# Softmax-weight transposes moved from the tensor engine to DMA transposes on the SP queue, with the fp16 high/low split taken before the transpose and the SP, PE, ACT and DVE schedules reordered

A Trainium2 kernel in raw Bass, reviewed for correctness before it was run.

## The reference

~~~python
import numpy as np
import jax
import jax.numpy as jnp
def _softmax(x, axis=-1):
    return jax.nn.softmax(x, axis=axis)
def _gelu(x):
    return jax.nn.gelu(x, approximate=True)
def _silu(x):
    return jax.nn.silu(x)
def _sigmoid(x):
    return jax.nn.sigmoid(x)
def _layernorm(x, axis=-1, eps=1e-05):
    m = jnp.mean(x, axis=axis, keepdims=True)
    v = jnp.var(x, axis=axis, keepdims=True)
    return (x - m) / jnp.sqrt(v + eps)
def _scatter_add(tgt, idx, src, axis=0):
    return tgt.at[idx].add(src)
def _segment_sum(src, seg, n):
    return jax.ops.segment_sum(src, seg, n)
kernel_name = 'mk_sandwich_d1_jaxref_r8_56838a'
def setup_inputs(seed: int=0):
    np.random.seed(seed)
    _w = jnp.asarray
    def _L0_attn_setup():
        import jax, jax.numpy as jnp
        import numpy as np
        key = jax.random.key(seed)
        k1, k2, k3 = jax.random.split(key, 3)
        N, S, D = (8, 256, 128)
        x = jax.random.normal(k1, (N, S, D), dtype=jnp.float32)
        std = np.sqrt(2.0 / D).astype(np.float32)
        w_lhs = jax.random.normal(k2, (1, 1, D), dtype=jnp.float32) * std
        w_rhs = jax.random.normal(k3, (1, 1, D), dtype=jnp.float32) * std
        return {'x': x, 'w_lhs': w_lhs, 'w_rhs': w_rhs}
    _L0_attn_in = _L0_attn_setup()
    def _L0_ffn_setup():
        import jax, jax.numpy as jnp
        import numpy as np
        D_IN, D_HID = (128, 512)
        def _ternary(key, shape):
            return jax.random.randint(key, shape, -1, 2).astype(jnp.float32)
        def _tlin(x, w, s):
            return jnp.einsum('bsi,oi->bso', x, w) * s
        key = jax.random.key(seed)
        ks = jax.random.split(key, 12)
        inv = lambda fan: 1.0 / np.sqrt(fan).astype(np.float32)
        return {'x': jax.random.normal(ks[0], (4, 256, D_IN), dtype=jnp.float32), 'w1_w': _ternary(ks[1], (D_HID, D_IN)), 'w1_s': jax.random.uniform(ks[2], (D_HID,), dtype=jnp.float32) * inv(D_IN), 'w2_w': _ternary(ks[3], (D_HID, D_IN)), 'w2_s': jax.random.uniform(ks[4], (D_HID,), dtype=jnp.float32) * inv(D_IN), 'h1_w': _ternary(ks[5], (D_HID, D_HID)), 'h1_s': jax.random.uniform(ks[6], (D_HID,), dtype=jnp.float32) * inv(D_HID), 'h2_w': _ternary(ks[7], (D_HID, D_HID)), 'h2_s': jax.random.uniform(ks[8], (D_HID,), dtype=jnp.float32) * inv(D_HID), 'w3_w': _ternary(ks[9], (D_IN, D_HID)), 'w3_s': jax.random.uniform(ks[10], (D_IN,), dtype=jnp.float32) * inv(D_HID)}
    _L0_ffn_in = _L0_ffn_setup()
    _d = {'L0_attn_x': _L0_attn_in['x'], 'L0_attn_w_lhs': _L0_attn_in['w_lhs'], 'L0_attn_w_rhs': _L0_attn_in['w_rhs'], 'L0_ffn_w1_w': _L0_ffn_in['w1_w'], 'L0_ffn_w1_s': _L0_ffn_in['w1_s'], 'L0_ffn_w2_w': _L0_ffn_in['w2_w'], 'L0_ffn_w2_s': _L0_ffn_in['w2_s'], 'L0_ffn_h1_w': _L0_ffn_in['h1_w'], 'L0_ffn_h1_s': _L0_ffn_in['h1_s'], 'L0_ffn_h2_w': _L0_ffn_in['h2_w'], 'L0_ffn_h2_s': _L0_ffn_in['h2_s'], 'L0_ffn_w3_w': _L0_ffn_in['w3_w'], 'L0_ffn_w3_s': _L0_ffn_in['w3_s']}
    _x0 = _d['L0_attn_x']
    _d['L0_attn_x'] = jax.random.normal(jax.random.fold_in(jax.random.key(seed), 1), (16, 512, 128), dtype=_x0.dtype)
    del _x0
    return _d
def reference(L0_attn_x, L0_attn_w_lhs, L0_attn_w_rhs, L0_ffn_w1_w, L0_ffn_w1_s, L0_ffn_w2_w, L0_ffn_w2_s, L0_ffn_h1_w, L0_ffn_h1_s, L0_ffn_h2_w, L0_ffn_h2_s, L0_ffn_w3_w, L0_ffn_w3_s):
    def _L0_attn_ref(x, w_lhs, w_rhs):
        import jax, jax.numpy as jnp
        import numpy as np
        lhs = x * w_lhs
        rhs = x * w_rhs
        scores = jnp.einsum('nsd,ntd->nst', lhs, rhs)
        attn = jax.nn.softmax(scores, axis=2)
        return jnp.einsum('nst,ntd->nsd', attn, x)
    def _L0_ffn_ref(x, w1_w, w1_s, w2_w, w2_s, h1_w, h1_s, h2_w, h2_s, w3_w, w3_s):
        import jax, jax.numpy as jnp
        import numpy as np
        D_IN, D_HID = (128, 512)
        def _ternary(key, shape):
            return jax.random.randint(key, shape, -1, 2).astype(jnp.float32)
        def _tlin(x, w, s):
            return jnp.einsum('bsi,oi->bso', x, w) * s
        h = jax.nn.silu(_tlin(x, w1_w, w1_s)) * _tlin(x, w2_w, w2_s)
        h = jax.nn.gelu(_tlin(h, h1_w, h1_s), approximate=False)
        h = jax.nn.gelu(_tlin(h, h2_w, h2_s), approximate=False)
        return _tlin(h, w3_w, w3_s)
    x = L0_attn_x
    x = x + _layernorm(_L0_attn_ref(_layernorm(x, axis=-1), L0_attn_w_lhs, L0_attn_w_rhs), axis=-1)
    x = x + _layernorm(_L0_ffn_ref(_layernorm(x, axis=-1), L0_ffn_w1_w, L0_ffn_w1_s, L0_ffn_w2_w, L0_ffn_w2_s, L0_ffn_h1_w, L0_ffn_h1_s, L0_ffn_h2_w, L0_ffn_h2_s, L0_ffn_w3_w, L0_ffn_w3_s), axis=-1)
    return x
_drawn_inputs = setup_inputs
def setup_inputs(seed=0):
    import zlib
    import numpy as np
    out = dict(_drawn_inputs(seed))
    spreads = {}
    factors = {}
    for name, (base, spread) in spreads.items():
        noise = np.random.default_rng([zlib.crc32(name.encode()), seed]).standard_normal(out[name].shape)
        drawn = base * np.exp(spread * noise) if base else spread * noise
        out[name] = jnp.asarray(drawn.astype(out[name].dtype))
    for name, factor in factors.items():
        out[name] = (out[name] * factor).astype(out[name].dtype)
    return out
~~~

## The kernel before

This version passed the check below.

Parts that the change does not touch are left out, as marked.

~~~python
from contextlib import ExitStack
import concourse.bass as bass
from concourse import mybir
def sandwich_kernel(
    nc: bass.Bass,
    x_dram: bass.AP,
    weights_dram: bass.AP,
    columns_dram: bass.AP,
    out_dram: bass.AP,
):
    f32, f32r, f16, i32 = mybir.dt.float32, mybir.dt.float32r, mybir.dt.float16, mybir.dt.int32
    ALU = mybir.AluOpType
    ACT = mybir.ActivationFunctionType
    AX = mybir.AxisListType
    N, S, D = x_dram.shape
    P = 128
    T = S // P
    K = (columns_dram.shape[1] - 3) // 4
    H = K * P
    W = weights_dram.shape[1]
    EPS = 1e-5
    W1, W2, W3 = 0, H, 2 * H
    H1, H2 = 3 * H, 3 * H + K * H
    WEIGHT_PARTS = [slice(W1, W3), slice(H1, (H1 + H2) // 2), slice((H1 + H2) // 2, H2),
                    slice(H2, (H2 + W) // 2), slice((H2 + W) // 2, W), slice(W3, H1)]
    S1, S2, SH1, SH2, S3, WL, WR = 0, K, 2 * K, 3 * K, 4 * K, 4 * K + 1, 4 * K + 2
    with ExitStack() as ctx:
        def sb(name, shape, dt):
            return ctx.enter_context(nc.sbuf_tensor(name, shape, dt))
        def ps(name):
            return ctx.enter_context(nc.psum_tensor(name, [P, S], f32))
        def sem(name):
            return ctx.enter_context(nc.semaphore(name))
# ... lines 34 to 57 left out
        aT_lo = sb("aT_lo", [P, S], f32r)
        x2T_hi = sb("x2T_hi", [P, S], f32r)
        x2T_lo = sb("x2T_lo", [P, S], f32r)
        neg_max = sb("neg_max", [P, T], f32)
        row_sum = sb("row_sum", [P, T], f32)
        exps = sb("exps", [P, T, S], f32)
        eT_hi = sb("eT_hi", [P, T, T, P], f16)
        eT_lo = sb("eT_lo", [P, T, T, P], f16)
        hA_hi, hB_hi, hC_hi = (sb(f"h{c}_hi", [P, K, S], f32r) for c in "ABC")
        hA_lo, hB_lo, hC_lo = (sb(f"h{c}_lo", [P, K, S], f32r) for c in "ABC")
        h_full = w_raw[:, 0:K * S].rearrange("p (k s) -> p k s", k=K)
        gate = w_raw[:, K * S:(K + 2) * S].rearrange("p (k s) -> p k s", k=2)
        yT = w_raw[:, (K + 2) * S:(K + 3) * S]
        ffn_base, y_out = (w_raw[:, n * S:(n + 1) * S].rearrange("p (t d) -> p t d", t=T) for n in (K + 3, K + 4))
        hid_bank = [ps(f"hid_bank{m}") for m in range(4)]
        score_bank = [ps(f"score_bank{m}") for m in range(2)]
        eT_bank = ps("eT_bank")
        mix_bank = ps("mix_bank")
        w3_bank = eT_bank
        xT_bank, x2T_bank = score_bank
        y_bank = mix_bank
        x_loaded = sem("x_loaded")
        x_res_loaded = sem("x_res_loaded")
        w_loaded = [sem(f"w_loaded{c}") for c in range(len(WEIGHT_PARTS))]
        columns_loaded = sem("columns_loaded")
        out_stored = sem("out_stored")
        x1_saved, x1_tail_loaded = sem("x1_saved"), sem("x1_tail_loaded")
        consts_zeroed = sem("consts_zeroed")
        consts_ready = sem("consts_ready")
        w_hi_ready, w_lo_ready = sem("w_hi_ready"), sem("w_lo_ready")
        lo_summed, lo_gathered, lo_known = sem("lo_summed"), sem("lo_gathered"), sem("lo_known")
        neg_wlr_ready = sem("neg_wlr_ready")
        xT_turned, x2T_turned, y_turned = sem("xT_turned"), sem("x2T_turned"), sem("y_turned")
        scores_done, eT_turned, pv_done = sem("scores_done"), sem("eT_turned"), sem("pv_done")
        gated_mm, h1_mm, h2_mm = sem("gated_mm"), sem("h1_mm"), sem("h2_mm")
        w3_mm = sem("w3_mm")
        xT_hi_ready = sem("xT_hi_ready")
        exp_done, eT_hi_ready = sem("exp_done"), sem("eT_hi_ready")
        gate_ready, gelu1_done, gelu2_done = sem("gate_ready"), sem("gelu1_done"), sem("gelu2_done")
        yT_ready, x2T_hi_ready = sem("yT_ready"), sem("x2T_hi_ready")
        max_ready, eT_lo_ready = sem("max_ready"), sem("eT_lo_ready")
        gated_done = sem("gated_done")
        hA_lo_ready, hB_lo_ready, hC_lo_ready = (sem(f"h{c}_lo_ready") for c in "ABC")
        xT_lo_ready = sem("xT_lo_ready")
        x2T_lo_ready, xn_lo_ready = sem("x2T_lo_ready"), sem("xn_lo_ready")
        x1_ready, y_ready = sem("x1_ready"), sem("y_ready")
        hA_hi_ready = sem("hA_hi_ready")
# ... lines 105 to 121 left out
        rs_eps = sb("rs_eps", [P, T], f32)
        def apart(eng):
            eng.sem_inc(waits_apart, 1)
        def wait_free(eng, semaphore, per, b, count):
# ... lines 126 to 145 left out
        def _(sp):
            def load_x(b):
                wait_free(sp, xn_ready, 1, b, 0)
                sp.dma_start(x_in[:, :, :], x_view(x_dram, b)).then_inc(x_loaded, 16)
            def load_x_res(a):
                wait_free(sp, att_base_ready, 1, a, 0)
                sp.dma_start(x_res[:, :, :], x_view(x_dram, a)).then_inc(x_res_loaded, 16)
            def save_x1(b):
                sp.wait_ge(x1_ready, b + 1)
                sp.dma_start(x1_all[:, b, :], x1[:, :, :].rearrange("p t d -> p (t d)")).then_inc(x1_saved, 16)
            def load_x1_tail(g):
                sp.wait_ge(x1_saved, g * 16 + 16)
                wait_free(sp, ffn_base_ready, 1, g, 0)
                sp.dma_start(x1_tail[:, :, :].rearrange("p t d -> p (t d)"), x1_all[:, g, :]).then_inc(x1_tail_loaded, 16)
            def store(g):
                sp.wait_ge(y_ready, g + 1)
                sp.dma_start(x_view(out_dram, g), y_out[:, :, :]).then_inc(out_stored, 16)
            def step(st):
                a, b, g = st.att, st.mid, st.tail
                if st.prep is not None:
                    load_x(st.prep)
                if g is not None:
                    load_x1_tail(g)
                    store(g)
                if b is not None:
                    save_x1(b)
                if a is not None:
                    load_x_res(a)
            def start():
                load_x_res(0)
                load_x(1)
                load_x(2)
                load_x_res(1)
                save_x1(0)
            def finish():
                load_x1_tail(N - 3)
                store(N - 3)
                load_x1_tail(N - 2)
                store(N - 2)
                save_x1(N - 1)
                load_x1_tail(N - 1)
                store(N - 1)
            def load_weights(c):
                part = WEIGHT_PARTS[c]
                sp.dma_start(w_raw[:, part], weights_dram[:, part]).then_inc(w_loaded[c], 16)
            load_x(0)
            sp.dma_start(columns[:, :], columns_dram).then_inc(columns_loaded, 16)
            for c in range(len(WEIGHT_PARTS)):
                load_weights(c)
            start()
            steps(sp, step)
            finish()
            sp.wait_ge(out_stored, 16 * N)
        @block.tensor
        def _(pe):
            def matmuls(out, pairs):
                for n, (lhs, rhs) in enumerate(pairs):
                    mm = nc.tensor.matmul(out, lhs, rhs, start=(n == 0), stop=(n == len(pairs) - 1))
                return mm
            def turn(bank, src, done):
                for t in range(T):
                    mm = nc.tensor.transpose(bank[:, t * P:(t + 1) * P], src[:, t * P:(t + 1) * P], ident[:, :])
                mm.then_inc(done, 1)
            def turn_x(b):
                pe.wait_ge(xn_ready, b + 1)
                wait_free(pe, exp_done, T, b, -1)
                turn(xT_bank, xn[:, :, :].rearrange("p t d -> p (t d)"), xT_turned)
            def scores(b, j):
                if j == 0:
                    pe.wait_ge(xT_lo_ready, b * 2 + 2)
                if j == 1:
                    wait_free(pe, x2T_lo_ready, 1, b, -1)
                wait_free(pe, exp_done, T, b, j - 1)
                rows = slice(j * P, (j + 1) * P)
                matmuls(score_bank[j % 2][:, :], [
                    (aT_hi[:, rows], xT_hi[:, :]), (aT_hi[:, rows], xT_lo[:, :]), (aT_lo[:, rows], xT_hi[:, :]),
                ]).then_inc(scores_done, 1)
            def turn_e(b, j):
                pe.wait_ge(exp_done, b * T + j + 1)
                if j == 0:
                    wait_free(pe, yT_ready, 1, b, -2)
                wait_free(pe, eT_lo_ready, T, b, j)
                turn(eT_bank, exps[:, j, :], eT_turned)
            def attend(b, j):
                if j == 0:
                    pe.wait_ge(xn_lo_ready, b + 1)
                    wait_free(pe, y_ready, 1, b, -2)
                    wait_free(pe, x1_ready, 1, b, 0)
                pe.wait_ge(eT_lo_ready, b * T + j + 1)
                pairs = []
                for t in range(T):
                    hi, lo = eT_hi[:, j, t, :], eT_lo[:, j, t, :]
                    pairs += [(hi, xn_hi[:, t, :]), (hi, xn_lo[:, t, :]), (lo, xn_hi[:, t, :])]
                matmuls(mix_bank[:, j * P:(j + 1) * P], pairs).then_inc(pv_done, 1)
            def turn_x2(b):
                pe.wait_ge(x2n_ready, b + 1)
                wait_free(pe, exp_done, T, b, 2 * T)
                wait_free(pe, x2T_lo_ready, 1, b, 0)
                turn(x2T_bank, x2n[:, :, :].rearrange("p t d -> p (t d)"), x2T_turned)
            def products(general, col, hi, lo):
                w = slice(col, col + P)
                pairs = [(w_hi[:, w], hi), (w_hi[:, w], lo)]
                return pairs + ([(w_lo[:, w], hi)] if general else [])
            def gated(general, b, m):
# ... lines 250 to 257 left out
                mm.then_inc(gated_mm, 1)
            def hidden(general, b, tiles, ks, w, hi, lo, lo_ready, bank_read, tiles_read, done):
                for m in tiles:
                    if 0 in ks:
# ... lines 262 to 273 left out
                       gated_done, lambda m: 3 + m // 2, h1_mm)
            def layer2(general, b, tiles, ks):
                hidden(general, b, tiles, ks, H2, hB_hi, hB_lo, hB_lo_ready,
                       gelu1_done, lambda m: m + 1, h2_mm)
            def layer3(general, b, ks):
                if 0 in ks:
                    wait_free(pe, eT_lo_ready, T, b, 3 * T)
                    wait_free(pe, yT_ready, 1, b, 0)
                for k in ks:
                    pe.wait_ge(hC_lo_ready, b * K + k + 1)
                    pairs = products(general, W3 + k * P, hC_hi[:, k, :], hC_lo[:, k, :])
                    for n, (lhs, rhs) in enumerate(pairs):
                        mm = nc.tensor.matmul(w3_bank[:, :], lhs, rhs, start=(k == 0 and n == 0),
                                              stop=(k == K - 1 and n == len(pairs) - 1))
                if K - 1 in ks:
                    mm.then_inc(w3_mm, 1)
            def turn_y(b):
                pe.wait_ge(yT_ready, b + 1)
                wait_free(pe, x1_ready, 1, b, 3)
                wait_free(pe, y_ready, 1, b, 0)
                turn(y_bank, yT, y_turned)
            def gather_lo():
                pe.wait_ge(lo_summed, len(WEIGHT_PARTS))
                nc.tensor.matmul(hid_bank[0][:, 0:len(WEIGHT_PARTS)], ones[:, :], lo_sum[:, :], start=True,
                                 stop=True).then_inc(lo_gathered, 1)
            def start():
                turn_x(0)
                scores(0, 0)
                scores(0, 1)
                turn_e(0, 0)
                scores(0, 2)
                scores(0, 3)
                turn_e(0, 1)
                turn_e(0, 2)
                turn_x(1)
                attend(0, 0)
                turn_e(0, 3)
                attend(0, 1)
                attend(0, 2)
                attend(0, 3)
                scores(1, 0)
                scores(1, 1)
                turn_e(1, 0)
                scores(1, 2)
                scores(1, 3)
                turn_e(1, 1)
                attend(1, 0)
                turn_e(1, 2)
                turn_x(2)
                attend(1, 1)
                turn_e(1, 3)
                turn_x2(0)
                gather_lo()
                attend(1, 2)
                attend(1, 3)
            def main(general):
                def step(st):
                    a, f, g = st.att, st.ffn, st.tail
                    if f is not None:
                        gated(general, f, 0)
# ... lines 334 to 355 left out
                    if a is not None:
                        scores(a, 2)
                    if f is not None:
                        layer1(general, f, (0,), (1,))
                    if a is not None:
                        scores(a, 3)
                        turn_e(a, 0)
                    if f is not None:
                        layer1(general, f, (1, 2), (1,))
                        layer1(general, f, (0,), (2,))
                        layer1(general, f, (3,), (1,))
                        layer1(general, f, (1,), (2,))
                        layer1(general, f, (0,), (3,))
                        layer1(general, f, (2,), (2,))
                    if g is not None:
                        turn_y(g)
                    if f is not None:
                        layer1(general, f, (1,), (3,))
                        layer1(general, f, (3,), (2,))
                        layer1(general, f, (2,), (3,))
                    if a is not None:
                        turn_e(a, 1)
                    if f is not None:
                        layer1(general, f, (3,), (3,))
                        layer2(general, f, (0,), (0,))
                    if st.prep is not None:
                        turn_x(st.prep)
                    if f is not None:
                        layer2(general, f, (1,), (0,))
                        layer2(general, f, (0,), (1,))
                        layer2(general, f, (2,), (0,))
                        layer2(general, f, (1,), (1,))
                        layer2(general, f, (0,), (2,))
                        layer2(general, f, (2,), (1,))
                        layer2(general, f, (3,), (0,))
                    if a is not None:
                        turn_e(a, 2)
                    if f is not None:
                        layer2(general, f, (3,), (1,))
                        layer2(general, f, (0,), (3,))
                        layer2(general, f, (1, 2), (2,))
                        layer2(general, f, (1,), (3,))
                        layer2(general, f, (3,), (2,))
                        layer2(general, f, (2,), (3,))
                    if a is not None:
                        attend(a, 0)
                        turn_e(a, 3)
                    if st.mid is not None:
                        turn_x2(st.mid)
                    if a is not None:
                        attend(a, 1)
                    if f is not None:
                        layer2(general, f, (3,), (3,))
                    if a is not None:
                        attend(a, 2)
                        attend(a, 3)
                def finish():
                    gated(general, N - 2, 0)
# ... lines 414 to 490 left out
        def _(act):
            def high_xT(b):
                act.wait_ge(xT_turned, b + 1)
                wait_free(act, scores_done, T, b, 0)
                nc.scalar.copy(xT_hi[:, :], xT_bank[:, :]).then_inc(xT_hi_ready, 1)
            def high_aT(b):
                nc.scalar.mul(aT_hi[:, :], xT_bank[:, :], neg_wlr[:, 0:1]).then_inc(xT_hi_ready, 1)
            def softmax(b, j):
                act.wait_ge(max_ready, b * T + j + 1)
                wait_free(act, eT_turned, T, b, j + 1 - T)
                if j == 0:
                    wait_free(act, rs_chain, 2, b, -1)
                nc.scalar.activation(exps[:, j, :], score_bank[j % 2][:, :], ACT.Exp, bias=neg_max[:, j:j + 1],
                                     scale=-1.0, accum_out=row_sum[:, j:j + 1]).then_inc(exp_done, 1)
            def high_e(b, j):
                act.wait_ge(eT_turned, b * T + j + 1)
                wait_free(act, pv_done, T, b, j + 1 - T)
                nc.scalar.copy(eT_hi[:, j, :, :].rearrange("p t s -> p (t s)"), eT_bank[:, :]).then_inc(eT_hi_ready, 1)
            def silu(b, m):
                if m == 0:
                    nc.scalar.activation(table_loader[:, :], columns[:, 0:1], ACT.Silu)
                act.wait_ge(gated_mm, b * K + m + 1)
                wait_free(act, gated_done, K, b, m - 1)
                nc.scalar.activation(gate[:, m % 2, :], hid_bank[2 * (m % 2)][:, :], ACT.Silu,
                                     scale=columns[:, S1 + m:S1 + m + 1]).then_inc(gate_ready, 1)
            def gelu(b, m, mm, col, last_lo, hi, hi_used, per, count, done):
                act.wait_ge(mm, b * K + m + 1)
                act.wait_ge(last_lo, b * K + m + 1)
                if m == 0:
                    wait_free(act, hi_used, per, b, count)
                scale = columns[:, col + m:col + m + 1]
                nc.scalar.activation(h_full[:, m, :], hid_bank[m][:, :], ACT.Gelu, scale=scale)
                nc.scalar.activation(hi[:, m, :], hid_bank[m][:, :], ACT.Gelu, scale=scale).then_inc(done, 1)
            def gelu1(b, m):
                gelu(b, m, h1_mm, SH1, hA_lo_ready, hB_hi, h2_mm, K, 0, gelu1_done)
            def gelu2(b, m):
                gelu(b, m, h2_mm, SH2, hB_lo_ready, hC_hi, w3_mm, 1, 0, gelu2_done)
            def scale_y(b):
                act.wait_ge(w3_mm, b + 1)
                wait_free(act, y_turned, 1, b, 0)
                nc.scalar.mul(yT[:, :], w3_bank[:, :], columns[:, S3:S3 + 1]).then_inc(yT_ready, 1)
            def high_x2T(b):
                act.wait_ge(x2T_turned, b + 1)
                wait_free(act, gated_mm, K, b, 0)
                nc.scalar.copy(x2T_hi[:, :], x2T_bank[:, :]).then_inc(x2T_hi_ready, 1)
            def high_weights(c):
                part = WEIGHT_PARTS[c]
                act.wait_ge(w_loaded[c], 16)
                nc.scalar.copy(w_hi[:, part], w_raw[:, part]).then_inc(w_hi_ready, 1)
            def sum_lo(c):
                part = WEIGHT_PARTS[c]
                act.wait_ge(w_lo_ready, c + 1)
                nc.scalar.activation(w_raw[:, part], w_lo[:, part].bitcast(f32), ACT.Abs,
                                     accum_out=lo_sum[:, c:c + 1]).then_inc(lo_summed, 1)
            def step(st):
# ... lines 546 to 551 left out
                if a is not None:
                    softmax(a, 0)
                    softmax(a, 1)
                if g is not None:
                    scale_y(g)
                if a is not None:
                    softmax(a, 2)
                    high_e(a, 0)
                    softmax(a, 3)
                if f is not None:
                    gelu1(f, 0)
                    gelu1(f, 1)
                    gelu1(f, 2)
                if a is not None:
                    high_e(a, 1)
                if f is not None:
                    gelu1(f, 3)
                if st.prep is not None:
                    high_xT(st.prep)
                    high_aT(st.prep)
                if a is not None:
                    high_e(a, 2)
                if f is not None:
                    gelu2(f, 0)
                    gelu2(f, 1)
                    gelu2(f, 2)
                if a is not None:
                    high_e(a, 3)
                if b is not None:
                    high_x2T(b)
                if f is not None:
                    gelu2(f, 3)
            def start():
                high_weights(0)
                high_weights(1)
                sum_lo(0)
                high_xT(0)
                high_aT(0)
                high_weights(2)
                high_weights(3)
                softmax(0, 0)
                softmax(0, 1)
                high_e(0, 0)
                high_e(0, 1)
                softmax(0, 2)
                softmax(0, 3)
                high_e(0, 2)
                high_xT(1)
                high_aT(1)
                high_e(0, 3)
                high_weights(4)
                high_weights(5)
                sum_lo(1)
                sum_lo(2)
                sum_lo(3)
                sum_lo(4)
                sum_lo(5)
                softmax(1, 0)
                softmax(1, 1)
                high_e(1, 0)
                high_e(1, 1)
                softmax(1, 2)
                softmax(1, 3)
                high_e(1, 2)
                high_xT(2)
                high_aT(2)
                high_e(1, 3)
                high_x2T(0)
            def finish():
                silu(N - 2, 0)
                silu(N - 2, 1)
                silu(N - 2, 2)
                silu(N - 2, 3)
# ... lines 625 to 647 left out
                scale_y(N - 1)
            act.wait_ge(columns_loaded, 16)
            act.wait_ge(neg_wlr_ready, 1)
            start()
            steps(act, step)
            finish()
        @block.vector
        def _(dve):
            def minus(out, a, b):
                return nc.vector.tensor_tensor(out, a, b, ALU.subtract)
            def statistics(norm, tile):
# ... lines 659 to 661 left out
            def aggregate(norm, b):
                dve.wait_ge(norm.stats_done, b + 1)
                apart(dve)
                for t in range(T):
                    op = nc.vector.bn_aggr(norm.mean_var[:, t, :], norm.stats[:, t, :])
                op.then_inc(norm.mean_var_done, 1)
            def row_max(b, j):
                dve.wait_ge(scores_done, b * T + j + 1)
                nc.vector.tensor_reduce(neg_max[:, j:j + 1], score_bank[j % 2][:, :], AX.X, ALU.min).then_inc(max_ready, 1)
            def low_e(b, j):
                dve.wait_ge(eT_hi_ready, b * T + j + 1)
                minus(eT_lo[:, j, :, :].rearrange("p t s -> p (t s)"), eT_bank[:, :],
                      eT_hi[:, j, :, :].rearrange("p t s -> p (t s)")).then_inc(eT_lo_ready, 1)
            def gated(b, m):
                wait_free(dve, hC_lo_ready, K, b, m + 1 - K)
                dve.wait_ge(gate_ready, b * K + m + 1)
                nc.vector.scalar_tensor_tensor(h_full[:, m, :], hid_bank[2 * (m % 2) + 1][:, :],
                                               columns[:, S2 + m:S2 + m + 1], gate[:, m % 2, :],
                                               ALU.mult, ALU.mult).then_inc(gated_done, 1)
            def high_A(b, m):
                if m == 0:
                    wait_free(dve, h1_mm, K, b, 0)
                dve.wait_ge(gated_done, b * K + m + 1)
                nc.vector.tensor_copy(hA_hi[:, m, :], h_full[:, m, :]).then_inc(hA_hi_ready, 1)
            def split_h(b, m, hi_ready, hi, lo, lo_ready):
                dve.wait_ge(hi_ready, b * K + m + 1)
                minus(lo[:, m, :], h_full[:, m, :], hi[:, m, :].bitcast(f32)).then_inc(lo_ready, 1)
            def low_A(b, m):
                split_h(b, m, hA_hi_ready, hA_hi, hA_lo, hA_lo_ready)
            def low_B(b, m):
# ... lines 692 to 694 left out
            def x_statistics(b):
                dve.wait_ge(x_loaded, b * 16 + 16)
                statistics(ln_x, lambda t: x_in[:, t, :])
            def low_xn(b):
                dve.wait_ge(xn_hi_ready, b + 1)
                minus(xn_lo[:, :, :], xn[:, :, :], xn_hi[:, :, :]).then_inc(xn_lo_ready, 1)
            def low_xT(b):
                dve.wait_ge(xT_hi_ready, b * 2 + 2)
                minus(xT_lo[:, :], xT_bank[:, :], xT_hi[:, :].bitcast(f32)).then_inc(xT_lo_ready, 1)
            def low_aT(b):
                dve.wait_ge(xT_hi_ready, b * 2 + 2)
                nc.vector.scalar_tensor_tensor(aT_lo[:, :], xT_bank[:, :], neg_wlr[:, 0:1], aT_hi[:, :].bitcast(f32),
                                               ALU.mult, ALU.subtract).then_inc(xT_lo_ready, 1)
            def scaled_add(norm, b, src, base, base_ready, out, done):
                dve.wait_ge(base_ready, b + 1)
                for t in range(T):
                    op = nc.vector.scalar_tensor_tensor(out[:, t, :], src[:, t * P:(t + 1) * P], norm.rstd[:, t:t + 1],
                                                        base[:, t, :], ALU.mult, ALU.add)
                op.then_inc(done, 1)
            def add_attention(b):
                wait_free(dve, x1_saved, 16, b, 0)
                wait_free(dve, x2n_ready, 1, b, 0)
                scaled_add(ln_att, b, mix_bank, att_base, att_base_ready, x1, x1_ready)
            def x1_statistics(b):
                dve.wait_ge(x1_ready, b + 1)
                statistics(ln_x1, lambda t: x1[:, t, :])
            def low_x2T(b):
                dve.wait_ge(x2T_hi_ready, b + 1)
                minus(x2T_lo[:, :], x2T_bank[:, :], x2T_hi[:, :].bitcast(f32)).then_inc(x2T_lo_ready, 1)
            def y_statistics(b):
                dve.wait_ge(y_turned, b + 1)
                statistics(ln_y, lambda t: y_bank[:, t * P:(t + 1) * P])
            def add_ffn(b):
                wait_free(dve, out_stored, 16, b, 0)
                scaled_add(ln_y, b, y_bank, ffn_base, ffn_base_ready, y_out, y_ready)
            def attention_statistics(b):
                dve.wait_ge(pv_done, b * T + T)
                statistics(ln_att, lambda t: mix_bank[:, t * P:(t + 1) * P])
            def low_weights(c):
                part = WEIGHT_PARTS[c]
                dve.wait_ge(w_hi_ready, c + 1)
                minus(w_lo[:, part], w_raw[:, part], w_hi[:, part].bitcast(f32)).then_inc(w_lo_ready, 1)
            def total_lo():
                dve.wait_ge(lo_gathered, 1)
                nc.vector.tensor_reduce(lo_total[:, :], hid_bank[0][:, 0:len(WEIGHT_PARTS)], AX.X, ALU.add).then_inc(lo_known, 1)
            def step(st):
# ... lines 741 to 748 left out
                if a is not None:
                    row_max(a, 0)
                if f is not None:
                    high_A(f, 2)
                    gated(f, 3)
                    low_A(f, 1)
                if a is not None:
                    row_max(a, 1)
                if st.prep is not None:
                    x_statistics(st.prep)
                if a is not None:
                    row_max(a, 2)
                if f is not None:
                    low_A(f, 2)
                    high_A(f, 3)
                if a is not None:
                    row_max(a, 3)
                if st.prep is not None:
                    aggregate(ln_x, st.prep)
                if f is not None:
                    low_A(f, 3)
                if b is not None:
                    add_attention(b)
                if a is not None:
                    low_xn(a)
                    low_e(a, 0)
                if g is not None:
                    y_statistics(g)
                if f is not None:
                    low_B(f, 0)
                if g is not None:
                    aggregate(ln_y, g)
                if f is not None:
                    low_B(f, 1)
                    low_B(f, 2)
                if b is not None:
                    x1_statistics(b)
                if a is not None:
                    low_e(a, 1)
                if b is not None:
                    aggregate(ln_x1, b)
                if f is not None:
                    low_B(f, 3)
                if st.prep is not None:
                    low_xT(st.prep)
                    low_aT(st.prep)
                if g is not None:
                    add_ffn(g)
                if a is not None:
                    low_e(a, 2)
                if f is not None:
                    low_C(f, 0)
                    low_C(f, 1)
                    low_C(f, 2)
                if a is not None:
                    low_e(a, 3)
                if b is not None:
                    low_x2T(b)
                if a is not None:
                    attention_statistics(a)
                if f is not None:
                    low_C(f, 3)
                if a is not None:
                    aggregate(ln_att, a)
            def start():
                x_statistics(0)
                aggregate(ln_x, 0)
                low_weights(0)
                low_weights(1)
                low_xT(0)
                low_aT(0)
                x_statistics(1)
                row_max(0, 0)
                aggregate(ln_x, 1)
                row_max(0, 1)
                low_weights(2)
                low_xn(0)
                low_e(0, 0)
                row_max(0, 2)
                row_max(0, 3)
                low_e(0, 1)
                low_weights(3)
                low_e(0, 2)
                x_statistics(2)
                low_xT(1)
                low_e(0, 3)
                aggregate(ln_x, 2)
                low_aT(1)
                attention_statistics(0)
                aggregate(ln_att, 0)
                low_weights(4)
                low_weights(5)
                low_xn(1)
                row_max(1, 0)
                row_max(1, 1)
                add_attention(0)
                x1_statistics(0)
                low_e(1, 0)
                row_max(1, 2)
                aggregate(ln_x1, 0)
                row_max(1, 3)
                low_e(1, 1)
                low_e(1, 2)
                low_xT(2)
                low_e(1, 3)
                total_lo()
                low_x2T(0)
                low_aT(2)
                attention_statistics(1)
                aggregate(ln_att, 1)
            def finish():
                gated(N - 2, 0)
                high_A(N - 2, 0)
                gated(N - 2, 1)
                low_A(N - 2, 0)
                high_A(N - 2, 1)
                gated(N - 2, 2)
# ... lines 866 to 911 left out
                add_ffn(N - 1)
            dve.wait_ge(columns_loaded, 16)
            nc.vector.scalar_tensor_tensor(neg_wlr[:, :], columns[:, WL:WL + 1], -1.0, columns[:, WR:WR + 1],
                                           ALU.mult, ALU.mult).then_inc(neg_wlr_ready, 1)
            dve.wait_ge(neg_wlr_ready, 1)
            start()
            steps(dve, step)
            finish()
        @block.gpsimd
        def _(pool):
# ... lines 922 to 952 left out
            def high_xn(b):
                pool.wait_ge(xn_ready, b + 1)
                wait_free(pool, pv_done, T, b, 0)
                apart(pool)
                nc.gpsimd.tensor_copy(xn_hi[:, :, :], xn[:, :, :]).then_inc(xn_hi_ready, 1)
# ... lines 958 to 966 left out
            def scaled_eps(b):
                pool.wait_ge(exp_done, b * T + T)
                nc.gpsimd.tensor_tensor(rs_squared[:, :], row_sum[:, :], row_sum[:, :], ALU.mult).then_inc(rs_chain, 1)
                pool.wait_ge(rs_chain, b * 2 + 1)
# ... lines 971 to 973 left out
            def shift_x(b):
                pool.wait_ge(x_res_loaded, b * 16 + 16)
                wait_free(pool, x1_ready, 1, b, 0)
                apart(pool)
                shifted(ln_att, x_res, att_base, att_base_ready)
            def step(st):
                a, b, g = st.att, st.mid, st.tail
                if a is not None:
                    high_xn(a)
                if st.prep is not None:
                    rstd(ln_x, st.prep)
                    normalize_x(st.prep)
                if g is not None:
                    rstd(ln_y, g)
                    shift_x1(g)
                if b is not None:
                    rstd(ln_x1, b)
                    normalize_x1(b)
# ... lines 992 to 1030 left out
def kernel(L0_attn_x, L0_attn_w_lhs, L0_attn_w_rhs, L0_ffn_w1_w, L0_ffn_w1_s, L0_ffn_w2_w, L0_ffn_w2_s,
# ... lines 1032 to 1049 left out
    args = [nc.dram_tensor(n, a.shape, mybir.dt.from_np(a.dtype), kind="ExternalInput").ap() for n, a in arrays.items()]
    shape = arrays["x_dram"].shape
    args.append(nc.dram_tensor("out_dram", shape, mybir.dt.float32, kind="ExternalOutput").ap())
# ... lines 1053 to 1056 left out
~~~

## The change

The exponentials used to be transposed on the tensor engine into a PSUM bank, then split into fp16 high and low parts by ACT and DVE. Now ACT writes the fp16 high part straight from the score bank, DVE subtracts it from the fp32 exponentials, and one SP DMA transpose per row block turns both halves into `eT`. This frees tensor-engine time and a PSUM bank, which becomes a dedicated `w3_bank`. The program order of SP, PE, ACT and DVE is rearranged so that the DMA latency is hidden behind FFN work.

~~~diff
--- before.py
+++ after.py
@@ -60,21 +60,20 @@
         x2T_lo = sb("x2T_lo", [P, S], f32r)
         neg_max = sb("neg_max", [P, T], f32)
         row_sum = sb("row_sum", [P, T], f32)
         exps = sb("exps", [P, T, S], f32)
-        eT_hi = sb("eT_hi", [P, T, T, P], f16)
-        eT_lo = sb("eT_lo", [P, T, T, P], f16)
+        e_split = sb("e_split", [P, T, 2, S], f16)
+        eT = sb("eT", [P, T, 2, T, P], f16)
         hA_hi, hB_hi, hC_hi = (sb(f"h{c}_hi", [P, K, S], f32r) for c in "ABC")
         hA_lo, hB_lo, hC_lo = (sb(f"h{c}_lo", [P, K, S], f32r) for c in "ABC")
         h_full = w_raw[:, 0:K * S].rearrange("p (k s) -> p k s", k=K)
         gate = w_raw[:, K * S:(K + 2) * S].rearrange("p (k s) -> p k s", k=2)
         yT = w_raw[:, (K + 2) * S:(K + 3) * S]
         ffn_base, y_out = (w_raw[:, n * S:(n + 1) * S].rearrange("p (t d) -> p t d", t=T) for n in (K + 3, K + 4))
         hid_bank = [ps(f"hid_bank{m}") for m in range(4)]
         score_bank = [ps(f"score_bank{m}") for m in range(2)]
-        eT_bank = ps("eT_bank")
+        w3_bank = ps("w3_bank")
         mix_bank = ps("mix_bank")
-        w3_bank = eT_bank
         xT_bank, x2T_bank = score_bank
         y_bank = mix_bank
         x_loaded = sem("x_loaded")
         x_res_loaded = sem("x_res_loaded")
@@ -87,16 +86,17 @@
         w_hi_ready, w_lo_ready = sem("w_hi_ready"), sem("w_lo_ready")
         lo_summed, lo_gathered, lo_known = sem("lo_summed"), sem("lo_gathered"), sem("lo_known")
         neg_wlr_ready = sem("neg_wlr_ready")
         xT_turned, x2T_turned, y_turned = sem("xT_turned"), sem("x2T_turned"), sem("y_turned")
-        scores_done, eT_turned, pv_done = sem("scores_done"), sem("eT_turned"), sem("pv_done")
+        scores_done, pv_done = sem("scores_done"), sem("pv_done")
         gated_mm, h1_mm, h2_mm = sem("gated_mm"), sem("h1_mm"), sem("h2_mm")
         w3_mm = sem("w3_mm")
         xT_hi_ready = sem("xT_hi_ready")
-        exp_done, eT_hi_ready = sem("exp_done"), sem("eT_hi_ready")
+        exp_done, e_lo_ready = sem("exp_done"), sem("e_lo_ready")
+        eT_landed = [sem(f"eT_landed{j}") for j in range(T)]
         gate_ready, gelu1_done, gelu2_done = sem("gate_ready"), sem("gelu1_done"), sem("gelu2_done")
         yT_ready, x2T_hi_ready = sem("yT_ready"), sem("x2T_hi_ready")
-        max_ready, eT_lo_ready = sem("max_ready"), sem("eT_lo_ready")
+        max_ready = sem("max_ready")
         gated_done = sem("gated_done")
         hA_lo_ready, hB_lo_ready, hC_lo_ready = (sem(f"h{c}_lo_ready") for c in "ABC")
         xT_lo_ready = sem("xT_lo_ready")
         x2T_lo_ready, xn_lo_ready = sem("x2T_lo_ready"), sem("xn_lo_ready")
@@ -159,25 +159,46 @@
                 sp.dma_start(x1_tail[:, :, :].rearrange("p t d -> p (t d)"), x1_all[:, g, :]).then_inc(x1_tail_loaded, 16)
             def store(g):
                 sp.wait_ge(y_ready, g + 1)
                 sp.dma_start(x_view(out_dram, g), y_out[:, :, :]).then_inc(out_stored, 16)
+            def turn_e(a, j):
+                sp.wait_ge(e_lo_ready, a * T + j + 1)
+                apart(sp)
+                wait_free(sp, pv_done, T, a, j + 1 - T)
+                apart(sp)
+                sp.dma_start_transpose(eT[:, j, :, :, :].rearrange("p h t s -> p (h t) s"),
+                                       e_split[:, j, :, :].rearrange("p h s -> p (h s)")).then_inc(eT_landed[j], 16)
             def step(st):
                 a, b, g = st.att, st.mid, st.tail
                 if st.prep is not None:
                     load_x(st.prep)
                 if g is not None:
                     load_x1_tail(g)
-                    store(g)
+                if a is not None:
+                    load_x_res(a)
+                    turn_e(a, 0)
                 if b is not None:
                     save_x1(b)
                 if a is not None:
-                    load_x_res(a)
+                    turn_e(a, 1)
+                    turn_e(a, 2)
+                    turn_e(a, 3)
+                if g is not None:
+                    store(g)
             def start():
                 load_x_res(0)
                 load_x(1)
                 load_x(2)
+                turn_e(0, 0)
+                turn_e(0, 1)
+                turn_e(0, 2)
+                turn_e(0, 3)
                 load_x_res(1)
+                turn_e(1, 0)
+                turn_e(1, 1)
                 save_x1(0)
+                turn_e(1, 2)
+                turn_e(1, 3)
             def finish():
                 load_x1_tail(N - 3)
                 store(N - 3)
                 load_x1_tail(N - 2)
@@ -219,23 +240,17 @@
                 rows = slice(j * P, (j + 1) * P)
                 matmuls(score_bank[j % 2][:, :], [
                     (aT_hi[:, rows], xT_hi[:, :]), (aT_hi[:, rows], xT_lo[:, :]), (aT_lo[:, rows], xT_hi[:, :]),
                 ]).then_inc(scores_done, 1)
-            def turn_e(b, j):
-                pe.wait_ge(exp_done, b * T + j + 1)
-                if j == 0:
-                    wait_free(pe, yT_ready, 1, b, -2)
-                wait_free(pe, eT_lo_ready, T, b, j)
-                turn(eT_bank, exps[:, j, :], eT_turned)
             def attend(b, j):
                 if j == 0:
                     pe.wait_ge(xn_lo_ready, b + 1)
                     wait_free(pe, y_ready, 1, b, -2)
                     wait_free(pe, x1_ready, 1, b, 0)
-                pe.wait_ge(eT_lo_ready, b * T + j + 1)
+                pe.wait_ge(eT_landed[j], b * 16 + 16)
                 pairs = []
                 for t in range(T):
-                    hi, lo = eT_hi[:, j, t, :], eT_lo[:, j, t, :]
+                    hi, lo = eT[:, j, 0, t, :], eT[:, j, 1, t, :]
                     pairs += [(hi, xn_hi[:, t, :]), (hi, xn_lo[:, t, :]), (lo, xn_hi[:, t, :])]
                 matmuls(mix_bank[:, j * P:(j + 1) * P], pairs).then_inc(pv_done, 1)
             def turn_x2(b):
                 pe.wait_ge(x2n_ready, b + 1)
@@ -276,9 +291,8 @@
                 hidden(general, b, tiles, ks, H2, hB_hi, hB_lo, hB_lo_ready,
                        gelu1_done, lambda m: m + 1, h2_mm)
             def layer3(general, b, ks):
                 if 0 in ks:
-                    wait_free(pe, eT_lo_ready, T, b, 3 * T)
                     wait_free(pe, yT_ready, 1, b, 0)
                 for k in ks:
                     pe.wait_ge(hC_lo_ready, b * K + k + 1)
                     pairs = products(general, W3 + k * P, hC_hi[:, k, :], hC_lo[:, k, :])
@@ -299,32 +313,24 @@
             def start():
                 turn_x(0)
                 scores(0, 0)
                 scores(0, 1)
-                turn_e(0, 0)
                 scores(0, 2)
                 scores(0, 3)
-                turn_e(0, 1)
-                turn_e(0, 2)
                 turn_x(1)
+                scores(1, 0)
+                scores(1, 1)
                 attend(0, 0)
-                turn_e(0, 3)
                 attend(0, 1)
                 attend(0, 2)
                 attend(0, 3)
-                scores(1, 0)
-                scores(1, 1)
-                turn_e(1, 0)
                 scores(1, 2)
                 scores(1, 3)
-                turn_e(1, 1)
-                attend(1, 0)
-                turn_e(1, 2)
                 turn_x(2)
-                attend(1, 1)
-                turn_e(1, 3)
                 turn_x2(0)
                 gather_lo()
+                attend(1, 0)
+                attend(1, 1)
                 attend(1, 2)
                 attend(1, 3)
             def main(general):
                 def step(st):
@@ -358,9 +364,8 @@
                     if f is not None:
                         layer1(general, f, (0,), (1,))
                     if a is not None:
                         scores(a, 3)
-                        turn_e(a, 0)
                     if f is not None:
                         layer1(general, f, (1, 2), (1,))
                         layer1(general, f, (0,), (2,))
                         layer1(general, f, (3,), (1,))
@@ -372,10 +377,8 @@
                     if f is not None:
                         layer1(general, f, (1,), (3,))
                         layer1(general, f, (3,), (2,))
                         layer1(general, f, (2,), (3,))
-                    if a is not None:
-                        turn_e(a, 1)
                     if f is not None:
                         layer1(general, f, (3,), (3,))
                         layer2(general, f, (0,), (0,))
                     if st.prep is not None:
@@ -387,10 +390,8 @@
                         layer2(general, f, (1,), (1,))
                         layer2(general, f, (0,), (2,))
                         layer2(general, f, (2,), (1,))
                         layer2(general, f, (3,), (0,))
-                    if a is not None:
-                        turn_e(a, 2)
                     if f is not None:
                         layer2(general, f, (3,), (1,))
                         layer2(general, f, (0,), (3,))
                         layer2(general, f, (1, 2), (2,))
@@ -398,9 +399,8 @@
                         layer2(general, f, (3,), (2,))
                         layer2(general, f, (2,), (3,))
                     if a is not None:
                         attend(a, 0)
-                        turn_e(a, 3)
                     if st.mid is not None:
                         turn_x2(st.mid)
                     if a is not None:
                         attend(a, 1)
@@ -496,17 +496,16 @@
             def high_aT(b):
                 nc.scalar.mul(aT_hi[:, :], xT_bank[:, :], neg_wlr[:, 0:1]).then_inc(xT_hi_ready, 1)
             def softmax(b, j):
                 act.wait_ge(max_ready, b * T + j + 1)
-                wait_free(act, eT_turned, T, b, j + 1 - T)
+                wait_free(act, e_lo_ready, T, b, j + 1 - T)
                 if j == 0:
                     wait_free(act, rs_chain, 2, b, -1)
+                wait_free(act, eT_landed[j], 16, b, 0)
+                nc.scalar.activation(e_split[:, j, 0, :], score_bank[j % 2][:, :], ACT.Exp, bias=neg_max[:, j:j + 1],
+                                     scale=-1.0)
                 nc.scalar.activation(exps[:, j, :], score_bank[j % 2][:, :], ACT.Exp, bias=neg_max[:, j:j + 1],
                                      scale=-1.0, accum_out=row_sum[:, j:j + 1]).then_inc(exp_done, 1)
-            def high_e(b, j):
-                act.wait_ge(eT_turned, b * T + j + 1)
-                wait_free(act, pv_done, T, b, j + 1 - T)
-                nc.scalar.copy(eT_hi[:, j, :, :].rearrange("p t s -> p (t s)"), eT_bank[:, :]).then_inc(eT_hi_ready, 1)
             def silu(b, m):
                 if m == 0:
                     nc.scalar.activation(table_loader[:, :], columns[:, 0:1], ACT.Silu)
                 act.wait_ge(gated_mm, b * K + m + 1)
@@ -555,29 +554,21 @@
                 if g is not None:
                     scale_y(g)
                 if a is not None:
                     softmax(a, 2)
-                    high_e(a, 0)
                     softmax(a, 3)
                 if f is not None:
                     gelu1(f, 0)
                     gelu1(f, 1)
                     gelu1(f, 2)
-                if a is not None:
-                    high_e(a, 1)
-                if f is not None:
                     gelu1(f, 3)
                 if st.prep is not None:
                     high_xT(st.prep)
                     high_aT(st.prep)
-                if a is not None:
-                    high_e(a, 2)
                 if f is not None:
                     gelu2(f, 0)
                     gelu2(f, 1)
                     gelu2(f, 2)
-                if a is not None:
-                    high_e(a, 3)
                 if b is not None:
                     high_x2T(b)
                 if f is not None:
                     gelu2(f, 3)
@@ -590,33 +581,25 @@
                 high_weights(2)
                 high_weights(3)
                 softmax(0, 0)
                 softmax(0, 1)
-                high_e(0, 0)
-                high_e(0, 1)
                 softmax(0, 2)
                 softmax(0, 3)
-                high_e(0, 2)
                 high_xT(1)
                 high_aT(1)
-                high_e(0, 3)
+                sum_lo(1)
+                sum_lo(2)
                 high_weights(4)
                 high_weights(5)
-                sum_lo(1)
-                sum_lo(2)
+                softmax(1, 0)
+                softmax(1, 1)
+                softmax(1, 2)
+                softmax(1, 3)
                 sum_lo(3)
                 sum_lo(4)
                 sum_lo(5)
-                softmax(1, 0)
-                softmax(1, 1)
-                high_e(1, 0)
-                high_e(1, 1)
-                softmax(1, 2)
-                softmax(1, 3)
-                high_e(1, 2)
                 high_xT(2)
                 high_aT(2)
-                high_e(1, 3)
                 high_x2T(0)
             def finish():
                 silu(N - 2, 0)
                 silu(N - 2, 1)
@@ -668,11 +651,10 @@
             def row_max(b, j):
                 dve.wait_ge(scores_done, b * T + j + 1)
                 nc.vector.tensor_reduce(neg_max[:, j:j + 1], score_bank[j % 2][:, :], AX.X, ALU.min).then_inc(max_ready, 1)
             def low_e(b, j):
-                dve.wait_ge(eT_hi_ready, b * T + j + 1)
-                minus(eT_lo[:, j, :, :].rearrange("p t s -> p (t s)"), eT_bank[:, :],
-                      eT_hi[:, j, :, :].rearrange("p t s -> p (t s)")).then_inc(eT_lo_ready, 1)
+                dve.wait_ge(exp_done, b * T + j + 1)
+                minus(e_split[:, j, 1, :], exps[:, j, :], e_split[:, j, 0, :]).then_inc(e_lo_ready, 1)
             def gated(b, m):
                 wait_free(dve, hC_lo_ready, K, b, m + 1 - K)
                 dve.wait_ge(gate_ready, b * K + m + 1)
                 nc.vector.scalar_tensor_tensor(h_full[:, m, :], hid_bank[2 * (m % 2) + 1][:, :],
@@ -753,56 +735,56 @@
                     gated(f, 3)
                     low_A(f, 1)
                 if a is not None:
                     row_max(a, 1)
+                if f is not None:
+                    low_A(f, 2)
                 if st.prep is not None:
                     x_statistics(st.prep)
                 if a is not None:
                     row_max(a, 2)
                 if f is not None:
-                    low_A(f, 2)
                     high_A(f, 3)
                 if a is not None:
                     row_max(a, 3)
+                if f is not None:
+                    low_A(f, 3)
                 if st.prep is not None:
                     aggregate(ln_x, st.prep)
-                if f is not None:
-                    low_A(f, 3)
+                if a is not None:
+                    low_e(a, 0)
                 if b is not None:
                     add_attention(b)
                 if a is not None:
+                    low_e(a, 1)
                     low_xn(a)
-                    low_e(a, 0)
+                    low_e(a, 2)
                 if g is not None:
                     y_statistics(g)
                 if f is not None:
                     low_B(f, 0)
                 if g is not None:
                     aggregate(ln_y, g)
                 if f is not None:
                     low_B(f, 1)
+                if a is not None:
+                    low_e(a, 3)
+                if f is not None:
                     low_B(f, 2)
                 if b is not None:
                     x1_statistics(b)
-                if a is not None:
-                    low_e(a, 1)
-                if b is not None:
                     aggregate(ln_x1, b)
                 if f is not None:
                     low_B(f, 3)
                 if st.prep is not None:
                     low_xT(st.prep)
                     low_aT(st.prep)
                 if g is not None:
                     add_ffn(g)
-                if a is not None:
-                    low_e(a, 2)
                 if f is not None:
                     low_C(f, 0)
                     low_C(f, 1)
                     low_C(f, 2)
-                if a is not None:
-                    low_e(a, 3)
                 if b is not None:
                     low_x2T(b)
                 if a is not None:
                     attention_statistics(a)
@@ -822,39 +804,39 @@
                 aggregate(ln_x, 1)
                 row_max(0, 1)
                 low_weights(2)
                 low_xn(0)
-                low_e(0, 0)
                 row_max(0, 2)
                 row_max(0, 3)
+                low_e(0, 0)
                 low_e(0, 1)
+                low_e(0, 2)
+                low_e(0, 3)
+                low_xT(1)
+                low_aT(1)
                 low_weights(3)
-                low_e(0, 2)
+                row_max(1, 0)
+                row_max(1, 1)
                 x_statistics(2)
-                low_xT(1)
-                low_e(0, 3)
                 aggregate(ln_x, 2)
-                low_aT(1)
+                low_weights(4)
+                low_weights(5)
                 attention_statistics(0)
                 aggregate(ln_att, 0)
-                low_weights(4)
-                low_weights(5)
                 low_xn(1)
-                row_max(1, 0)
-                row_max(1, 1)
+                row_max(1, 2)
+                row_max(1, 3)
+                low_e(1, 0)
+                low_e(1, 1)
                 add_attention(0)
                 x1_statistics(0)
-                low_e(1, 0)
-                row_max(1, 2)
                 aggregate(ln_x1, 0)
-                row_max(1, 3)
-                low_e(1, 1)
                 low_e(1, 2)
+                low_e(1, 3)
                 low_xT(2)
-                low_e(1, 3)
+                low_aT(2)
                 total_lo()
                 low_x2T(0)
-                low_aT(2)
                 attention_statistics(1)
                 aggregate(ln_att, 1)
             def finish():
                 gated(N - 2, 0)
@@ -981,8 +963,9 @@
                 if a is not None:
                     high_xn(a)
                 if st.prep is not None:
                     rstd(ln_x, st.prep)
+                if st.prep is not None:
                     normalize_x(st.prep)
                 if g is not None:
                     rstd(ln_y, g)
                     shift_x1(g)
~~~

## The check

The check is the build for the chip, then a run in the instruction-level simulator with its race detector on. The run must end, and the outputs must be finite and agree with the reference within bounds. The ways it can end:

A. it passes
B. a data race: two accesses to the same memory (SBUF, PSUM or DRAM) that nothing orders, a PSUM bank conflict among them
C. a semaphore race: a wait that different increments can meet, or an increment or clear that is not ordered with a wait and can change what the wait sees
D. deadlock or hang: instructions wait on each other for ever, whether the build finds the cycle, the simulator stops, or the run times out
E. NaN or inf turns up in an output or on the way
F. wrong values: finite, but they differ from the reference by more than the check allows
G. a read of memory that was never written or still holds another tile's data, or an access out of bounds
H. the build refuses the kernel: no space, an operand or instruction that the hardware rules do not allow, or a check of the builder such as low-precision accumulation
I. the chip stops the program with an error

## The review, before the run

Values: N=16, S=512, T=4, K=4. From the visible start and finish code, a step appears to carry att a=2..15, prep a+1, mid a-1, ffn a-2 and tail a-3. `wait_free` reads as a wait for `per*b + count`.

**`e_split`.** ACT writes half 0 in `softmax(b,j)`, DVE writes half 1 in `low_e`, and the SP DMA reads both.
- `softmax` waits for `e_lo_ready` at (b-1)*4+j+1, so the previous DVE read is over. It also waits for `eT_landed[j]` at 16b, so the previous DMA is over.
- `low_e` inherits the DMA ordering through `exp_done`.
- The high-part activation carries no increment. The next activation on the same in-order engine does, as the existing `gelu` pair already does for `h_full`.

**`exps`, `neg_max`, `row_sum`.** `exps` is now read only by `low_e`, covered by the same `e_lo_ready` wait. `row_max(b,j)` follows `scores(b,j)`, which waits for `exp_done` at 4b+j-1, at or past the old reader. `row_sum` keeps its `rs_chain` wait.

**`eT`.** The DMA writes it and `attend` reads it.
- `turn_e` waits for `pv_done` at (a-1)*4+j+1.
- `attend` waits for `eT_landed[j]` at 16b+16.

**Semaphore counts.** Each `eT_landed[j]` has at most one DMA in flight, because the next needs `pv_done` from the attend that saw the full count. Partial increments from two transfers cannot mix, the hazard that the Trainium skill's "DMA: Bandwidth & Descriptors" describes. No visible wait uses `waits_apart`, so the extra SP increments should be harmless.

**PSUM.** Four hidden, two score, one `w3_bank` and one `mix_bank` make eight banks. `layer3` waits for `yT_ready` at b, so `scale_y(b-1)` has left `w3_bank`. The removed cross-waits guarded only the old sharing with `eT_bank`. The second ACT read of a score bank ends before `exp_done`.

**Deadlock, start.**
- SP reaches `turn_e(0,0)` after `load_x(2)`, which needs `normalize_x(1)`. The old order ran `turn_x(1)` before `attend(0,0)`, so that normalization cannot depend on attention.
- `softmax(1,0)` needs `eT_landed[0]` and `scaled_eps(0)`. Neither needs later ACT work.
- `load_x_res(1)` needs `shift_x(0)`, hence `attend(0,*)` and `aggregate(ln_att, 0)`. DVE's preceding `low_weights(4)` and `low_weights(5)` need `high_weights(4)` and `high_weights(5)`, which ACT runs before `softmax(1,0)`.
- `gather_lo` needs `sum_lo(5)`, after `softmax(1,3)`. That needs only scores, maxima and batch-0 transposes.

**Deadlock, steps.**
- `load_x_res(a)` waits for `shift_x(a-1)`. It must precede `add_attention(a-1)`, so it belongs to the previous Pool step.
- `save_x1(b)` sits after `turn_e(a,0)`, matching DVE's `low_e(a,0)`, `add_attention(b)`.
- `low_e(a,3)` follows `low_B(f,1)`, whose chain through `turn_y(g)` needs `add_attention(b)`, earlier on DVE.
- `store(g)` at the end of the step still precedes next step's `add_ffn`. `attend(a,0)` needs `add_ffn(g)`, which of the stores needs only those up to `store(g-1)`.

**Reordered statistics.** `aggregate(ln_x,2)` is safe because `load_x(2)` waited for `xn_ready` 2.

**Layout and numerics.** With block c of 128 columns transposed into `[:, c, :]`, `eT[p,j,h,t,s]` is `e_split[s,j,h,t*128+p]`, as `attend` expects. Exponentials are at most 1, and the fp16 pair has the former precision.

**Space.** `e_split` plus `eT` take 16 KiB per partition against 8 before. The known tensors come to about 170 KiB, or about 202 if `x1_all` is in SBUF, below the roughly 208 KiB usable that the Trainium skill's "SBUF — State Buffer" gives.

**Least trusted: `sp.dma_start_transpose`.** It goes SBUF to SBUF, from a 2-D [128,1024] source to a 3-D [128,8,128] destination. It meets the two-byte and multiple-of-16 rules. The 32-byte start alignment rests on allocation behind small tensors such as `neg_max`, and block order rests on the builder's convention. All transposes share the SP queue, so no second transpose stream exists. Pool's start order is not shown, but it is unchanged.

Chances: A 78, B 4, C 2, D 4, E 1, F 4, G 1, H 5, I 1.

Forecast: A.

## The result

The version passed the check. It also gave the right result on a Trainium2 chip.

## Why

The build, the simulator run with its race detector, and a Trainium2 run all came out right. Reading `wait_free` as "wait for `per*b + count`" (its body is left out), these lines account for it. No run with any of them removed is shown.

**`e_split` used again while a DMA reads it.** `low_e`'s semaphore says only that DVE is done with the old halves: it has read the high one and written the low one. `wait_free(act, eT_landed[j], 16, b, 0)` covers the SP transpose. In the start code this wait carries real weight. `scores(1, 0)` and `scores(1, 1)` stand before `attend(0, 0)` on PE, so nothing on PE's side shows that the first trip's transposes have landed. `softmax(1, 0)` needs `eT_landed[0]` at 16, which is exactly `turn_e(0, 0)`. Without the wait, ACT could overwrite the high half, and DVE after it the low half, while the DMA still reads them (not run). In trip 1, `scores(1, 2)` and `scores(1, 3)` come after `attend(0, 3)`, so there the same order also follows through PE.

**`eT` rewritten.** `wait_free(sp, pv_done, T, a, j + 1 - T)` holds the transpose of trip a, row j until the previous trip's `attend` of that row is done. `attend` waits for `eT_landed[j]` at 16b+16. There is one semaphore per row, and the next transfer on it cannot start before its previous count was seen. So 16 increments always belong to one transfer. A single shared `eT_landed` could have been filled by partial increments of two transfers (not run).

**Two reads of a score bank.** `softmax` now reads the bank twice, and only the second activation increments `exp_done`. `scores(b, j)` waits for 4b+j-1, the end of `softmax(b, j-2)` on the same bank. The same increment tells `low_e` that both the fp16 half and `exps` exist. On the first activation it would have released PE and DVE too early (not run).

**SP order.** SP now carries the transposes, which used to sit on PE, and the wait on `pv_done`, which used to sit in ACT's `high_e`, so its program order matters. In the start code `load_x_res(1)` stands below the four `turn_e(0, j)`. It waits for `att_base_ready` 1, from `shift_x(0)`. That uses `ln_att`, whose statistics need `attend(0, 3)`, which needs `turn_e(0, 3)`. Had it been left directly after `load_x(2)`, above the transposes, SP would wait for work that needs its own later DMAs. That would be a deadlock, if the left-out `shifted` uses those statistics as its name and arguments suggest (not run). In a step, `store(g)` goes last. The last store that `add_ffn(g)` waits for is `store(g-1)`, issued one step earlier.

**PSUM.** `w3_bank` is now a bank of its own, so the waits on `eT_lo_ready` and on `yT_ready` at b-2, which arbitrated the shared bank, could go. `layer3` keeps `wait_free(pe, yT_ready, 1, b, 0)`, which holds off until `scale_y` has read the previous result. Four hidden, two score, `w3_bank` and `mix_bank` fill the eight banks.

**Numbers.** The high half is an fp16 Exp of the same scores, and `low_e` subtracts it from the fp32 `exps`. The rounding of the high half goes into the low half, up to the low half's own fp16 rounding, as before. The split had to come before the transpose because the transpose moves two-byte elements. `row_sum` still comes from the fp32 activation. The matching outputs support the block order that `attend` indexes as `eT[:, j, 0, t, :]`.

The evidence does not settle which waits are strictly necessary, nor what `apart(sp)` is needed for.

## On a chip

The Trainium skill's "DMA: Bandwidth & Descriptors" describes silent corruption on silicon, ending with an ok status, when DMA transposes from two streams are in flight together. Here the only transposing DMA in the code shown is `sp.dma_start_transpose`, all on SP, so that condition does not arise there. The stated chip run gave the right result, though a right result there cannot exclude a rare timing.

## The review in hindsight

The forecast was right. The steps that decided it were the pair of checks on `e_split`, that `softmax` waits for `e_lo_ready` and also for `eT_landed[j]`, and the remark that each `eT_landed[j]` has at most one DMA in flight. The doubt about `sp.dma_start_transpose`, its shapes and alignment, was fair and was closed by the build and the matching outputs.

One step was too short: "That needs only scores, maxima and batch-0 transposes", said of `softmax(1,3)`. On DVE, `row_max(1, 3)` stands behind `attention_statistics(0)` and `low_xn(1)`. The first needs `pv_done` at 4. The second needs `xn_hi_ready` from Pool's `high_xn(1)`, which itself waits for `pv_done` at 4. On PE, `scores(1, 2)` stands behind `attend(0, 3)`. All of that closes without a cycle, so the conclusion stands, but program order on each engine belongs in such a chain.

The review also gave the `eT_landed[j]` wait in `softmax` without noting where no other order in the code shown stands in for it: trip 1, rows 0 and 1, whose scores are issued before any `attend`.

## What to carry to other kernels

When a transpose moves from an engine to a DMA, check that whatever rewrites the source waits for the DMA's completion, that readers of the destination wait for it too, and that the next transfer into the destination waits for its last reader. A compute semaphore that guarded the old reader need not cover the DMA. Give each slot in flight its own semaphore, and see that the next transfer cannot start before the full 16 was seen. Then walk the issuing queue in program order: every wait placed ahead of the new DMA must not depend, through any engine, on that DMA's result. Check the start code apart from the steady loop, since a different order there can make a wait that looks redundant essential.
